# A change to a kernel

A Trainium2 kernel in Tile for eight cores. Each change is traced through the code before it is run; then its result is given, and at the end why.

## The inputs

From the reference program:

~~~python
kernel_name = 'mk_perceiver_d1_seqx_r2_a7460b'
~~~

The reference program's inputs, by name, type and shape, before any split over the cores:

~~~text
x: bfloat16 [32, 32, 512]
ctx_1024: bfloat16 [32, 257, 512]
mask_1x1xSxS2_ff0: bfloat16 [1, 1, 32, 257]
L0_xattn_Wq: bfloat16 [512, 512]
L0_xattn_bq: bfloat16 [512]
L0_xattn_Wk: bfloat16 [512, 512]
L0_xattn_bk: bfloat16 [512]
L0_xattn_Wv: bfloat16 [512, 512]
L0_xattn_bv: bfloat16 [512]
L0_xattn_Wo: bfloat16 [512, 512]
L0_xattn_bo: bfloat16 [512]
L0_attn_Wqkv: bfloat16 [1536, 512]
L0_attn_bqkv: bfloat16 [1536]
L0_attn_Wproj: bfloat16 [512, 512]
L0_attn_bproj: bfloat16 [512]
L0_attn_qn_w: bfloat16 [32]
L0_attn_kn_w: bfloat16 [32]
L0_ffn_mix_kernel: bfloat16 [3, 512]
L0_ffn_W1: bfloat16 [9, 512, 128]
L0_ffn_b1: bfloat16 [9, 128]
L0_ffn_W2: bfloat16 [9, 128, 512]
L0_ffn_b2: bfloat16 [9, 512]
L0_ffn_Wo1: bfloat16 [512, 128]
L0_ffn_bo1: bfloat16 [128]
L0_ffn_Wo2: bfloat16 [128, 9]
L0_ffn_bo2: bfloat16 [9]
L0_ffn_gamma: bfloat16 [512]
L0_ffn_beta: bfloat16 [512]
~~~

## The kernel

This version passes the check below.

~~~python
from contextlib import ExitStack
import concourse.bass as bass
from concourse import mybir
from concourse.replica_groups import CoreAddress, get_dma_mask_from_physical, logical_to_physical_core_id as physical
F32 = mybir.dt.float32
BF = mybir.dt.bfloat16
HF = mybir.dt.float16
ALU = mybir.AluOpType
ACTF = mybir.ActivationFunctionType
AX = mybir.AxisListType
CORES = ("core_a", "core_b", "hbm")
def input_shard_spec():
    return {"x": (CORES, None, None), "ctx_1024": (CORES, None, None)}
def kernel(tc, ins, outs):
    nc = tc.nc
    out = outs[0]
    x_in = ins["x"][:, :, :].rearrange("b s d -> (b s) d")
    ctx_in = ins["ctx_1024"][:, :, :].rearrange("b s d -> (b s) d")
    NB, NK = 4, 257
    SC = 1.0 / (32.0 ** 0.5)
    TB = [0, 256, 512, 756]
    OFF = [0, 1, 2, 15]
    E = mybir.EngineType
    with (
        tc.sbuf_pool(name="const", bufs=1) as cp,
        tc.sbuf_pool(name="work", bufs=1) as wp,
        tc.psum_pool(name="ps", bufs=1) as pp,
        tc.manual_schedule(engines={E.PE, E.DVE, E.Activation, E.Pool, E.SP}),
        ExitStack() as stack,
    ):
        BUFS = {"X": 2, "A": 4, "S": 2}
        phase = ExitStack()
        pools = {"X": pp, "S": pp}
        for t_ in "XXSS":
            pp.tile([128, 512], F32, name="ps" + t_, tag=t_, bufs=2)
        def next_phase():
            phase.close()
            pools["A"] = phase.enter_context(tc.psum_pool(name="psa", bufs=1))
        next_phase()
        stack.callback(phase.close)
        def ps(tag, shape=(128, 512), dt=F32):
            return pools[tag].tile(list(shape), dt, name="ps" + tag, tag=tag, bufs=BUFS[tag])
        mm = nc.tensor.matmul
        act = nc.scalar.activation
        ts = nc.vector.tensor_scalar
        tt = nc.vector.tensor_tensor
        C = cp.tile
        ctxT = [C([128, 4, 272], BF, name=f"ctxT{b}") for b in range(NB)]
        def load_ctx(b):
            nc.sync.dma_start_transpose(out=ctxT[b][:], in_=ctx_in[TB[b]:TB[b] + 272, :])
        def load_T(name, cols=512, key=None, r0=0):
            t = C([128, 4, cols], BF, name=name)
            nc.sync.dma_start_transpose(out=t[:], in_=ins[key][r0:r0 + cols, :])
            return t
        x_sb = C([128, 512], BF, name="x_sb")
        rows1 = C([128, 128], BF, name="rows1")
        rows2 = C([128, 128], BF, name="rows2")
        brow = C([128, 528], BF, name="brow")
        mask_sb = C([128, NK], BF, name="mask_sb")
        r4 = lambda k: ins[k][:].rearrange("(r p) -> r p", p=128)
        warm = C([128, 512], BF, name="warm")
        nc.vector.memset(warm[:], 0.0)
        nc.vector.memset(rows1[:], 0.0)
        every = [C([128, 7, 256], BF, name=f"every{h}") for h in range(2)]
        for h in range(2):
            nc.vector.memset(every[h][:], 0.0)
        wkT = C([128, 4, 512], BF, name="wkT")
        load_ctx(0)
        nc.sync.dma_start_transpose(out=wkT[:, :, 0:256], in_=ins["L0_xattn_Wk"][0:256, :])
        nc.sync.dma_start_transpose(out=wkT[:, :, 256:512], in_=ins["L0_xattn_Wk"][256:512, :])
        nc.scalar.preload_act_table_set("natural_log_exp_and_others")
        nc.scalar.dma_start(out=x_sb[:], in_=x_in)
        nc.scalar.dma_start(out=rows1[0:4, :], in_=r4("L0_xattn_bq"))
        nc.scalar.dma_start(out=rows1[4:8, :], in_=r4("L0_xattn_bk"))
        nc.scalar.dma_start(out=rows1[8:12, :], in_=r4("L0_xattn_bv"))
        mask2 = ins["mask_1x1xSxS2_ff0"][0, 0, :, :]
        nc.scalar.dma_start(out=mask_sb[:], in_=mask2.unsqueeze(0).to_broadcast([4, 32, NK]))
        load_ctx(1)
        wqT = load_T("wqT", key="L0_xattn_Wq")
        load_ctx(2)
        load_ctx(3)
        wvT = load_T("wvT", key="L0_xattn_Wv")
        woT = load_T("woT", key="L0_xattn_Wo")
        def load_nat(name, key):
            t = C([128, 4, 512], BF, name=name)
            nc.sync.dma_start(out=t[:], in_=ins[key][:, :].rearrange("(o p) d -> p o d", p=128))
            return t
        woN = load_nat("woN", "L0_xattn_Wo")
        wkT2 = load_T("wkT2", key="L0_attn_Wqkv", r0=512)
        ident = C([128, 128], F32, name="ident")
        nc.gpsimd.memset(ident[:], 0.0)
        nc.gpsimd.affine_select(out=ident[:], in_=ident[:], compare_op=ALU.not_equal, fill=1.0, base=0,
                                pattern=[[-1, 128]], channel_multiplier=1)
        idb = C([128, 128], BF, name="idb")
        nc.gpsimd.tensor_copy(idb[:], ident[:])
        idh = C([128, 128], HF, name="idh")
        nc.gpsimd.tensor_copy(idh[:], ident[:])
        eps6 = C([128, 1], F32, name="eps6")
        nc.gpsimd.memset(eps6[:], 1e-6)
        eps5 = C([128, 1], F32, name="eps5")
        nc.gpsimd.memset(eps5[:], 1e-5)
        bdq = C([128, NB, 4, 4, 32], HF, name="bdq")
        nc.gpsimd.memset(bdq[:, 0:1], 0.0)
        nc.gpsimd.memset(rows2[:], 0.0)
        nc.gpsimd.memset(brow[:], 0.0)
        nc.gpsimd.memset(bdq[:, 1:4], 0.0)
        nmask = C([128, NK], F32, name="nmask")
        nc.gpsimd.tensor_scalar(nmask[:], mask_sb[:], -1.0, None, ALU.mult)
        nc.gpsimd.dma_start(out=rows2[0:12, :], in_=r4("L0_attn_bqkv"))
        nc.gpsimd.dma_start(out=rows2[12:21, :], in_=ins["L0_ffn_b1"][:, :])
        nc.gpsimd.dma_start(out=rows2[21:22, :], in_=r4("L0_ffn_bo1"))
        for r, k in ((22, "L0_attn_qn_w"), (23, "L0_attn_kn_w")):
            nc.gpsimd.dma_start(out=rows2[r:r + 1, :], in_=ins[k][:].rearrange("(o u d) -> o u d", o=1, u=1).to_broadcast([1, 4, 32]))
        nc.gpsimd.dma_start(out=rows2[24:36, :], in_=ins["L0_ffn_mix_kernel"][:, :].rearrange("j (c p) -> (j c) p", p=128))
        nc.gpsimd.dma_start(out=brow[0:9, 0:512], in_=ins["L0_ffn_b2"][:, :])
        nc.gpsimd.dma_start(out=brow[9:10, 0:512], in_=ins["L0_xattn_bo"][:].rearrange("(o d) -> o d", o=1))
        nc.gpsimd.dma_start(out=brow[10:11, 0:512], in_=ins["L0_attn_bproj"][:].rearrange("(o d) -> o d", o=1))
        nc.gpsimd.dma_start(out=brow[11:12, 512:521], in_=ins["L0_ffn_bo2"][:].rearrange("(o d) -> o d", o=1))
        bqr = C([1, 1536], BF, name="bqr")
        nc.gpsimd.dma_start(out=bqr[:], in_=ins["L0_attn_bqkv"][:].rearrange("(o d) -> o d", o=1))
        ones = C([128, 128], HF, name="ones")
        nc.gpsimd.memset(ones[:], 1.0)
        bones = C([128, 4, 32], BF, name="bones")
        nc.gpsimd.memset(bones[:], 1.0)
        nc.gpsimd.affine_select(out=bones[:], in_=bones[:], compare_op=ALU.is_ge, fill=0.0, base=0,
                                pattern=[[-32, 4], [0, 32]], channel_multiplier=1)
        nc.gpsimd.affine_select(out=bones[:], in_=bones[:], compare_op=ALU.is_ge, fill=0.0, base=31,
                                pattern=[[32, 4], [0, 32]], channel_multiplier=-1)
        qsel = C([128, 4, 32], HF, name="qsel")
        nc.gpsimd.tensor_tensor(qsel[:, 0:1, :], idh[:, 0:32].unsqueeze(1), idh[:, 32:64].unsqueeze(1), ALU.add)
        nc.gpsimd.tensor_tensor(qsel[:, 0:1, :], qsel[:, 0:1, :], idh[:, 64:96].unsqueeze(1), ALU.add)
        nc.gpsimd.tensor_tensor(qsel[:, 0:1, :], qsel[:, 0:1, :], idh[:, 96:128].unsqueeze(1), ALU.add)
        nc.gpsimd.tensor_copy(qsel[:, 1:4, :], qsel[:, 0:1, :].to_broadcast([128, 3, 32]))
        sel910 = C([128, 1], HF, name="sel910")
        nc.gpsimd.tensor_tensor(sel910[:], idh[:, 9:10], idh[:, 10:11], ALU.add)
        sb_ = C([16, 4], HF, name="sb_")
        i16 = idh[0:16, 0:16].rearrange("p (b j) -> p b j", j=4)
        nc.gpsimd.tensor_tensor(sb_[:], i16[:, :, 0], i16[:, :, 1], ALU.add)
        nc.gpsimd.tensor_tensor(sb_[:], sb_[:], i16[:, :, 2], ALU.add)
        nc.gpsimd.tensor_tensor(sb_[:], sb_[:], i16[:, :, 3], ALU.add)
        yT = C([128, 4, NB, 34], HF, name="yT")
        onesm = C([128, 128], BF, name="onesm")
        nc.gpsimd.memset(onesm[:], 1.0 / 512)
        def bias_mm(o, rows, r, n=4, w=128, stop=False):
            mm(o, lhsT=rows[:], rhs=idh[:, r:r + n].unsqueeze(2).to_broadcast([128, n, w]), start=True, stop=stop,
               skip_group_check=True)
        def brow_mm(o, r, cols, start, src=None):
            mm(o, lhsT=idh[:, r:r + 1].to_broadcast([128, 128]), rhs=(src or brow)[:, cols], start=start, stop=False,
               skip_group_check=True)
        clT = C([128, 4, 4, 4], BF, name="clT")
        for b in range(NB):
            nc.gpsimd.tensor_copy(clT[:, :, b, :], ctxT[b][:, :, OFF[b] + 256:OFF[b] + 257].to_broadcast([128, 4, 4]))
        junk = C([128, 512], HF, name="junk")
        def mean_act(m_, i, src):
            act(junk[:], src, ACTF.Copy, scale=1.0 / 512, accum_out=m_[:, i:i + 1])
        def centre(t, c, src, m_, i):
            nc.gpsimd.tensor_tensor(t, src, m_[:, i:i + 1].to_broadcast([128, 512]), ALU.subtract)
        brc = C([128, 512], HF, name="brc")
        woC = C([128, 4, 512], HF, name="woC")
        wpC = C([128, 4, 512], HF, name="wpC")
        wom = C([128, 4], F32, name="wom")
        wpm = C([128, 4], F32, name="wpm")
        def w_mean(wN, m_, copy=nc.vector.tensor_copy, p=None):
            p = ps("S", (128, 4)) if p is None else p
            for c in range(4):
                for o in range(4):
                    mm(p[:, c:c + 1], lhsT=wN[:, o, c * 128:(c + 1) * 128], rhs=onesm[:, 0:1], start=(o == 0), stop=(o == 3))
            copy(m_[:, 0:4], p[:])
        pw = ps("X")
        for _ in range(48):
            mm(pw[:, 0:86], lhsT=warm[:, 0:128], rhs=warm[:, 0:86], start=True, stop=True)
        st = wp.tile([128, 6], F32, name="st")
        nc.vector.bn_stats(st[:], x_sb[:])
        mv = wp.tile([128, 2], F32, name="mv")
        nc.vector.bn_aggr(mv[:], st[:])
        lv = wp.tile([128, 1], F32, name="lv")
        act(lv[:], mv[:, 1:2], ACTF.Ln, bias=eps5[:])
        rs = wp.tile([128, 1], F32, name="rs")
        act(rs[:], lv[:], ACTF.Exp, scale=-0.5)
        xn = wp.tile([128, 512], HF, name="xn")
        ts(xn[:], x_sb[:], mv[:, 0:1], rs[:], ALU.subtract, ALU.mult)
        pR = ps("S", (128, 16), BF)
        nc.tensor.transpose(pR[:], rows1[0:16, :], idb[0:16, 0:16])
        par1 = C([128, 12], F32, name="par1")
        nc.vector.tensor_copy(par1[:], pR[:, 0:12])
        kT = [C([128, 4, 258], HF, name=f"kT{b}") for b in range(NB)]
        def k_mm(b, g):
            p = ps("A", (128, NK))
            for c in range(4):
                mm(p[:], lhsT=wkT[:, c, g * 128:(g + 1) * 128], rhs=ctxT[b][:, c, OFF[b]:OFF[b] + NK],
                   start=(c == 0), stop=(c == 3))
            return p
        def k_evac(b, g, p, eng):
            if eng == "act":
                act(kT[b][:, g, 0:NK], p[:], ACTF.Identity, bias=par1[:, 4 + g:5 + g])
            else:
                ts(kT[b][:, g, 0:NK], p[:], par1[:, 4 + g:5 + g], None, ALU.add)
        for g in range(4):
            k_evac(0, g, k_mm(0, g), "act" if g < 3 else "dve")
        pxn = ps("S", (128, 4, 128), HF)
        for c in range(4):
            nc.tensor.transpose(pxn[:, c, :], xn[:, c * 128:(c + 1) * 128], idh[:])
        xnT = wp.tile([128, 4, 128], HF, name="xnT")
        nc.vector.tensor_copy(xnT[:], pxn[:])
        for g in range(4):
            k_evac(1, g, k_mm(1, g), "act" if g % 2 == 0 else "dve")
        xc = C([128, 512], HF, name="xc")
        ts(xc[:], x_sb[:], mv[:, 0:1], None, ALU.subtract)
        pq = ps("S", (128, 4, 128))
        for g in range(4):
            for c in range(4):
                mm(pq[:, g, :], lhsT=wqT[:, c, g * 128:(g + 1) * 128], rhs=xnT[:, c, :], start=(c == 0), stop=(c == 3))
        qT = wp.tile([128, 4, 128], HF, name="qT")
        tt(qT[:], pq[:], par1[:, 0:4].unsqueeze(2).to_broadcast([128, 4, 128]), ALU.add)
        for j in range(4):
            r = slice(32 * j, 32 * j + 32)
            ts(bdq[r, :, :, j, :].rearrange("p b g q -> p g b q"),
               qT[r, :, :].rearrange("p g (b q) -> p g b q", b=4), -SC, None, ALU.mult)
        rsum = C([128, NB, 4], F32, name="rsum")
        rinv = C([128, NB, 4], F32, name="rinv")
        nmax = C([128, NB, 4], F32, name="nmax")
        P = [C([128, 4, 258], HF, name=f"P{b}") for b in range(NB)]
        Apl = C([128, 4, 16], HF, name="Apl")
        def s_block(b, g):
            p = ps("SX"[g % 2], (128, NK))
            mm(p[:], lhsT=bdq[:, b, g, :, :].rearrange("p j q -> p (j q)"), rhs=kT[b][:, g, 0:NK], start=True, stop=True)
            sm = wp.tile([128, NK], F32, name="sm", bufs=4)
            nc.vector.tensor_tensor_reduce(out=sm[:], in0=p[:], in1=nmask[:], scale=1.0, scalar=3.0e38,
                                           op0=ALU.add, op1=ALU.min, accum_out=nmax[:, b, g:g + 1])
            act(P[b][:, g, 0:NK], sm[:], ACTF.Exp, bias=nmax[:, b, g:g + 1], scale=-1.0, accum_out=rsum[:, b, g:g + 1])
        PT = [C([128, 4, 2, 128], HF, name=f"PT{b}") for b in range(NB)]
        Pn = [C([128, 4, 256], HF, name=f"Pn{b}") for b in range(3)]
        Pl = C([128, NB, 4], HF, name="Pl")
        def s_norm(b):
            nc.vector.reciprocal(rinv[:, b, :], rsum[:, b, :])
            if b < 3:
                nc.gpsimd.tensor_tensor(Pn[b][:], P[b][:, :, 0:256], rinv[:, b, :].unsqueeze(2).to_broadcast([128, 4, 256]), ALU.mult)
            else:
                for g in range(4):
                    ts(P[b][:, g, 0:256], P[b][:, g, 0:256], rinv[:, b, g:g + 1], None, ALU.mult)
            mul = nc.gpsimd.tensor_tensor if b < 3 else tt
            mul(Pl[:, b, :].unsqueeze(2), P[b][:, :, 256:257], rinv[:, b, :].unsqueeze(2), ALU.mult)
            mul(Apl[:, :, 4 * b:4 * b + 4], Pl[:, b, :].unsqueeze(2).to_broadcast([128, 4, 4]),
                bones[:, :, 0:1].rearrange("p j o -> p o j").to_broadcast([128, 4, 4]), ALU.mult)
        V = [C([128, 2, 512], HF, name=f"V{b}") for b in range(NB)]
        def v_mm(b, h):
            p = ps("A")
            for c in range(4):
                mm(p[:], lhsT=ctxT[b][:, c, OFF[b] + h * 128:OFF[b] + (h + 1) * 128], rhs=wvT[:, c, :],
                   start=(c == 0), stop=(c == 3))
            return p
        def v_block(b, h, eng):
            p = v_mm(b, h)
            if eng == "act":
                nc.scalar.copy(V[b][:, h, :], p[:])
            elif eng == "dve":
                nc.vector.tensor_copy(V[b][:, h, :], p[:])
            else:
                nc.gpsimd.tensor_copy(V[b][:, h, :], p[:])
        def k_block(b, g, eng):
            k_evac(b, g, k_mm(b, g), eng)
        k_block(2, 0, "act")
        k_block(2, 1, "act")
        k_block(2, 2, "act")
        k_block(2, 3, "dve")
        s_block(0, 0)
        s_block(0, 1)
        k_block(3, 0, "act")
        s_block(0, 2)
        k_block(3, 1, "dve")
        s_block(0, 3)
        k_block(3, 2, "act")
        s_block(1, 0)
        brm = C([128, 1], F32, name="brm")
        mean_act(brm, 0, brow[:, 0:512])
        centre(brc[:], 0, brow[:, 0:512], brm, 0)
        k_block(3, 3, "dve")
        s_block(1, 1)
        pR2_ = ps("S", (128, 128), BF)
        nc.tensor.transpose(pR2_[:], rows2[:], idb[:])
        par = C([128, 36], F32, name="par")
        nc.vector.tensor_copy(par[:], pR2_[:, 0:36])
        wqk = C([128, 1], F32, name="wqk")
        nc.vector.tensor_tensor(wqk[:], par[:, 22:23], par[:, 23:24], ALU.mult)
        nc.vector.tensor_scalar(wqk[:], wqk[:], SC, None, ALU.mult)
        v_block(0, 0, "act")
        s_block(1, 2)
        s_norm(0)
        nc.sync.dma_start_transpose(out=PT[0][:].rearrange("p g h t -> p (g h) t"), in_=Pn[0][:].rearrange("p g k -> p (g k)"))
        wqT2 = load_T("wqT2", key="L0_attn_Wqkv", r0=0)
        v_block(0, 1, "dve")
        s_block(1, 3)
        s_block(2, 0)
        w_mean(woN, wom)
        v_block(1, 0, "act")
        s_block(2, 1)
        s_norm(1)
        nc.sync.dma_start_transpose(out=PT[1][:].rearrange("p g h t -> p (g h) t"), in_=Pn[1][:].rearrange("p g k -> p (g k)"))
        v_block(1, 1, "act")
        s_block(2, 2)
        s_block(2, 3)
        v_block(2, 0, "act")
        s_block(3, 0)
        s_norm(2)
        nc.sync.dma_start_transpose(out=PT[2][:].rearrange("p g h t -> p (g h) t"), in_=Pn[2][:].rearrange("p g k -> p (g k)"))
        wvT2 = load_T("wvT2", key="L0_attn_Wqkv", r0=1024)
        wpN = load_nat("wpN", "L0_attn_Wproj")
        wpT = load_T("wpT", key="L0_attn_Wproj")
        wo1 = C([128, 4, 128], BF, name="wo1")
        nc.sync.dma_start(out=wo1[:], in_=ins["L0_ffn_Wo1"][:, :].rearrange("(c p) m -> p c m", p=128))
        wo2 = C([128, 9], BF, name="wo2")
        nc.sync.dma_start(out=wo2[:], in_=ins["L0_ffn_Wo2"][:, :])
        w2 = C([128, 9, 512], BF, name="w2")
        nc.sync.dma_start(out=w2[:], in_=ins["L0_ffn_W2"][:, :, :].rearrange("e m d -> m e d"))
        w1 = C([128, 9, 4, 128], BF, name="w1")
        nc.sync.dma_start(out=w1[:], in_=ins["L0_ffn_W1"][:, :, :].rearrange("e (c p) m -> p e c m", p=128))
        def bc(name, ap, n):
            t = C([128, n], BF, name=name)
            nc.sync.dma_start(out=t[:], in_=ap.rearrange("(o d) -> o d", o=1).to_broadcast([128, n]))
            return t
        gam_bc = bc("gam_bc", ins["L0_ffn_gamma"][:], 512)
        bet_bc = bc("bet_bc", ins["L0_ffn_beta"][:], 512)
        for c in range(4):
            centre(woC[:, c, :], c, woT[:, c, :], wom, c)
        s_block(3, 1)
        v_block(2, 1, "dve")
        s_block(3, 2)
        s_block(3, 3)
        p = ps("A", (128, 4, 16))
        for g in range(4):
            for c in range(4):
                mm(p[:, g, :], lhsT=wvT[:, c, g * 128:(g + 1) * 128], rhs=clT[:, c, :, :].rearrange("p b j -> p (b j)"),
                   start=(c == 0), stop=(c == 3))
        VT = C([128, 4, 16], HF, name="VT")
        tt(VT[:].rearrange("p g (b j) -> p (g b) j", j=4), p[:].rearrange("p g (b j) -> p (g b) j", j=4),
           bones[:, :, 0].unsqueeze(1).to_broadcast([128, 16, 4]), ALU.mult)
        v_block(3, 0, "act")
        s_norm(3)
        p = ps("A", (16, 4, 128), HF)
        for g in range(4):
            nc.tensor.transpose(p[:, g, :], VT[:, g, :], idh[:])
        VL = C([16, 512], HF, name="VL")
        v_block(3, 1, "act")
        nc.vector.tensor_copy(VL[:], p[:].rearrange("p g d -> p (g d)"))
        def o_block(b):
            for g in range(4):
                for j in range(4):
                    col = slice((4 * g + j) * 32, (4 * g + j) * 32 + 32)
                    q = slice(32 * j, 32 * j + 32)
                    for h in range(2):
                        mm(pO[g // 2][q, g % 2, b, :], lhsT=V[b][:, h, col], rhs=PT[b][:, g, h, q], start=False,
                           stop=(b == 3 and h == 1), skip_group_check=True)
        pX = [ps("X", (128, 2, 128)) for _ in range(2)]
        def resid_bias(r, start):
            for g in range(4):
                mm(pX[g // 2][:, g % 2, :], lhsT=brc[:, g * 128:(g + 1) * 128], rhs=idh[:, r:r + 1].to_broadcast([128, 128]),
                   start=(start and g % 2 == 0), stop=False, skip_group_check=True)
        for i in range(2):
            p = ps("A", (128, 2, 2, 128), HF)
            for g in range(2):
                for h in range(2):
                    nc.tensor.transpose(p[:, g, h, :], P[3][:, 2 * i + g, h * 128:(h + 1) * 128], idh[:])
            (nc.scalar.copy if i == 1 else nc.vector.tensor_copy)(PT[3][:, 2 * i:2 * i + 2], p[:])
        pl = ps("S", (16, 4, 128))
        for g in range(4):
            mm(pl[:, g, :], lhsT=Apl[:, g, :], rhs=qsel[:].rearrange("p b q -> p (b q)"), start=True, stop=True)
        PL = C([16, 4, 128], HF, name="PL")
        tt(PL[:].rearrange("p g (b q) -> p g b q", b=4), pl[:].rearrange("p g (b q) -> p g b q", b=4),
           sb_[:].unsqueeze(1).unsqueeze(3).to_broadcast([16, 4, 4, 32]), ALU.mult)
        pO = [ps("A", (128, 2, NB, 32)) for _ in range(2)]
        for i in range(2):
            bias_mm(pO[i][:].rearrange("p g b q -> p g (b q)"), rows1, 8 + 2 * i, 2)
        o_block(0)
        o_block(1)
        o_block(2)
        dg = C([128, 12, 128], BF, name="dg")
        def diag(j):
            m = par[:, 24 + 4 * j:28 + 4 * j].unsqueeze(2).to_broadcast([128, 4, 128])
            nc.gpsimd.tensor_tensor(dg[:, 4 * j:4 * j + 4, :], idb[:].unsqueeze(1).to_broadcast([128, 4, 128]), m, ALU.mult)
        for j in range(3):
            diag(j)
        iota9 = C([128, 9], mybir.dt.uint32, name="iota9")
        nc.gpsimd.iota(iota9[:], pattern=[[1, 9]], base=0, channel_multiplier=0, allow_small_or_imprecise_dtypes=True)
        oh = C([128, 128], HF, name="oh")
        nc.gpsimd.memset(oh[:], 0.0)
        nc.gpsimd.memset(yT[:], 0.0)
        wo2f = C([128, 9], F32, name="wo2f")
        nc.gpsimd.tensor_copy(wo2f[:], wo2[:])
        for g in range(4):
            mm(pO[g // 2][:, g % 2, :, :].rearrange("p b q -> p (b q)"), lhsT=VL[:, g * 128:(g + 1) * 128], rhs=PL[:, g, :],
               start=False, stop=False, skip_group_check=True)
        o_block(3)
        oT = wp.tile([128, 4, 128], HF, name="oT")
        nc.vector.tensor_copy(oT[:, 0:2, :], pO[0][:].rearrange("p g b q -> p g (b q)"))
        nc.scalar.copy(oT[:, 2:4, :], pO[1][:].rearrange("p g b q -> p g (b q)"))
        resid_bias(9, True)
        for g in range(4):
            mm(pX[g // 2][:, g % 2, :], lhsT=xc[:, g * 128:(g + 1) * 128], rhs=idh[:], start=False, stop=False, skip_group_check=True)
        def resid_T(w, o):
            for c, g in [(c, g) for c in (0, 1) for g in range(4)] + [(c, g) for h in (0, 2) for c in (2, 3) for g in (h, h + 1)]:
                if True:
                    mm(pX[g // 2][:, g % 2, :], lhsT=w[:, c, g * 128:(g + 1) * 128], rhs=o[:, c, :], start=False, stop=(c == 3),
                       skip_group_check=True)
        def norm_scale(nm, fill1, fill2, dt=F32):
            sq = wp.tile([128, 4, 128], BF, name="sq")
            act(sq[:, 0:2, :], pX[0][:], ACTF.Square)
            act(sq[:, 2:4, :], pX[1][:], ACTF.Square)
            fill1(sq)
            p = ps("S", (128, 128))
            for c in range(4):
                mm(p[:], lhsT=onesm[:], rhs=sq[:, c, :], start=(c == 0), stop=(c == 3))
            fill2()
            rb = wp.tile([128, 128], dt, name=nm)
            lb = wp.tile([128, 128], F32, name=nm + "l")
            act(lb[:], p[:], ACTF.Ln, bias=eps5[:])
            act(rb[:], lb[:], ACTF.Exp, scale=-0.5)
            return rb
        resid_T(woC, oT)
        next_phase()
        pk = [ps("A", (128, 2, 128)) for _ in range(2)]
        pq = [ps("A", (128, 2, 128)) for _ in range(2)]
        H2 = (slice(0, 2), slice(2, 4))
        sqk = wp.tile([128, 4, 128], BF, name="sqk")
        sqq = wp.tile([128, 4, 128], BF, name="sqq")
        kb = wp.tile([128, 4, 128], HF, name="kb")
        qw = wp.tile([128, 4, 128], HF, name="qw")
        rk = wp.tile([128, 4, 4, 32], F32, name="rk")
        rq = wp.tile([128, 16], F32, name="rq")
        x1T = wp.tile([128, 4, 128], HF, name="x1T")
        sq = wp.tile([128, 4, 128], BF, name="sq1")
        nc.scalar.copy(x1T[:, 0:2, :], pX[0][:])
        act(sq[:, 2:4, :], pX[1][:], ACTF.Square)
        tt(sq[:, 0:2, :], x1T[:, 0:2, :], x1T[:, 0:2, :], ALU.mult)
        nc.vector.tensor_copy(x1T[:, 2:4, :], pX[1][:])
        def qk_mm(p, w, i, cs):
            for c in cs:
                for g in range(2):
                    col = slice((2 * i + g) * 128, (2 * i + g + 1) * 128)
                    mm(p[i][:, g, :], lhsT=w[:, c, col], rhs=x1T[:, c, :], start=(c == 0 and g == 0), stop=False,
                       skip_group_check=True)
        def qk_bias(p, i, r):
            for g in range(2):
                mm(p[i][:, g, :], lhsT=bqr[0:1, r + (2 * i + g) * 128:r + (2 * i + g + 1) * 128], rhs=std[:], start=False, stop=True,
                   skip_group_check=True)
        def k_sum(i):
            mm(pR2[i][:].rearrange("p g j k -> p (g j) k"), lhsT=bones[:].rearrange("p j i -> p (j i)"),
               rhs=ev32[:].unsqueeze(1).to_broadcast([128, 8, 32]), start=True, stop=False, skip_group_check=True)
            for b in range(NB):
                for j in range(4):
                    mm(pR2[i][32 * b:32 * b + 32, :, j, :], lhsT=bones[:, j, :], rhs=sqk[:, H2[i], 32 * b:32 * b + 32],
                       start=False, stop=True, skip_group_check=True)
        def k_ln(i):
            act(rk[:, H2[i]], pR2[i][:], ACTF.Ln, scale=1.0 / 32)
        def k_exp(i):
            act(rk[:, H2[i]], rk[:, H2[i]], ACTF.Exp, scale=-0.5)
        qk_mm(pq, wqT2, 0, (0, 1))
        qk_mm(pq, wqT2, 1, (0, 1))
        pst = ps("S", (128, 160))
        for c in (2, 3, 0, 1):
            mm(pst[0:1, 0:128], lhsT=onesm[:, 0:1], rhs=sq[:, c, :], start=(c == 2), stop=(c == 1))
        for c in range(4):
            mm(pst[:, 128:129], lhsT=sq[:, c, :], rhs=onesm[:, 0:1], start=(c == 0), stop=(c == 3))
        ls = wp.tile([1, 128], F32, name="ls")
        std = wp.tile([1, 128], HF, name="std")
        act(ls[:], pst[0:1, 0:128], ACTF.Ln, bias=eps5[0:1, :])
        act(std[:], ls[:], ACTF.Exp, scale=0.5)
        lc = wp.tile([128, 1], F32, name="lc")
        rcol = wp.tile([128, 1], F32, name="rcol")
        act(lc[:], pst[:, 128:129], ACTF.Ln, bias=eps5[:])
        act(rcol[:], lc[:], ACTF.Exp, scale=-0.5)
        ev = wp.tile([128, 1], F32, name="ev")
        ts(ev[:], pst[:, 128:129], 1e-5, 1e-6, ALU.add, ALU.mult)
        ev32 = wp.tile([128, 32], BF, name="ev32")
        ts(ev32[:], qsel[:, 0, :], ev[:], 32.0, ALU.mult, ALU.mult)
        qk_mm(pq, wqT2, 0, (2, 3))
        qk_mm(pq, wqT2, 1, (2, 3))
        qk_mm(pk, wkT2, 0, (0, 1))
        for i in range(2):
            qk_bias(pq, i, 0)
            act(sqq[:, H2[i]], pq[i][:], ACTF.Square)
            ts(qw[:, H2[i]], pq[i][:], wqk[:], None, ALU.mult)
        qk_mm(pk, wkT2, 0, (2, 3))
        qk_bias(pk, 0, 512)
        act(sqk[:, H2[0]], pk[0][:], ACTF.Square)
        nc.vector.tensor_copy(kb[:, H2[0]], pk[0][:])
        prq = pst[:, 144:160]
        for g in range(4):
            mm(prq[:, 4 * g:4 * g + 4], lhsT=sqq[:, g, :], rhs=bones[:, :, 0], start=True, stop=True)
        act(rq[:], prq, ACTF.Ln, scale=1.0 / 32, bias=ev[:])
        act(rq[:], rq[:], ACTF.Exp, scale=-0.5)
        qk_mm(pk, wkT2, 1, range(4))
        qk_bias(pk, 1, 512)
        act(sqk[:, H2[1]], pk[1][:], ACTF.Square)
        nc.vector.tensor_copy(kb[:, H2[1]], pk[1][:])
        pR2 = [ps("S", (128, 2, 4, 32)) for _ in range(2)]
        k_sum(0)
        k_ln(0)
        k_sum(1)
        k_exp(0)
        k_ln(1)
        k_exp(1)
        next_phase()
        pS4 = pools["A"].tile([128, 4, 512], F32, name="pS4")
        for g in range(4):
            for j in range(4):
                r = slice(32 * j, 32 * j + 32)
                for b in range(NB):
                    mm(pS4[32 * b:32 * b + 32, j, 32 * g:32 * g + 32], lhsT=qw[r, g, 32 * b:32 * b + 32],
                       rhs=kb[r, g, 32 * b:32 * b + 32], start=True, stop=True, tile_position=(32 * j, 32 * b))
        pv = ps("S")
        mm(pv[:], lhsT=std[:], rhs=bqr[:, 1024:1536], start=True, stop=False)
        for c in range(4):
            mm(pv[:], lhsT=x1T[:, c, :], rhs=wvT2[:, c, :], start=False, stop=(c == 3))
        v2 = wp.tile([128, 512], HF, name="v2")
        act(v2[:], pv[:], ACTF.Copy, scale=rcol[:])
        L = wp.tile([128, 4, 4, 32], F32, name="L")
        Ex = wp.tile([128, 16, 32], HF, name="Ex")
        ExT = wp.tile([128, 16, 32], HF, name="ExT")
        mx2 = wp.tile([128, 16], F32, name="mx2")
        L3 = L[:].rearrange("p g j k -> p (g j) k")
        hh = (slice(0, 8), slice(8, 16))
        def l_mul(i):
            tt(L[:, H2[i]].rearrange("p g j k -> p j g k"), pS4[:, :, 64 * i:64 * i + 64].rearrange("p j (g k) -> p j g k", g=2),
               rq[:, hh[i]].rearrange("p (g j) -> p j g", g=2).unsqueeze(3).to_broadcast([128, 4, 2, 32]), ALU.mult)
        def l_mulk(i, eng):
            eng.tensor_tensor(L[:, H2[i]], L[:, H2[i]], rk[:, H2[i]], ALU.mult)
        def l_max(i):
            nc.vector.tensor_reduce(mx2[:, hh[i]], L3[:, hh[i], :], AX.X, ALU.max)
        def l_exp(i, eng):
            eng.tensor_tensor(L3[:, hh[i], :], L3[:, hh[i], :], mx2[:, hh[i]].unsqueeze(2).to_broadcast([128, 8, 32]), ALU.subtract)
            act(Ex[:, hh[i], :], L3[:, hh[i], :], ACTF.Exp)
        def l_T(i):
            nc.vector.transpose(ExT[:, hh[i], :].rearrange("p h q -> p (h q)"), Ex[:, hh[i], :].rearrange("p h q -> p (h q)"))
        l_mul(0)
        l_mul(1)
        w_mean(wpN, wpm, lambda o, i: act(o, i, ACTF.Copy, scale=-1.0), pS4[:, 3, 508:512])
        l_mulk(0, nc.vector)
        l_mulk(1, nc.gpsimd)
        l_max(0)
        l_max(1)
        l_exp(0, nc.gpsimd)
        l_exp(1, nc.vector)
        l_T(0)
        l_T(1)
        w2s = wp.tile([128, 9], F32, name="w2s")
        w2C = C([128, 9, 512], HF, name="w2C")
        def w2_sum(e0, n):
            nc.vector.tensor_reduce(w2s[:, e0:e0 + n], w2[:, e0:e0 + n, :], AX.X, ALU.add)
        def w2_sum_act(e):
            act(junk[:], w2[:, e, :], ACTF.Copy, accum_out=w2s[:, e:e + 1])
        def w2_scale(e0, n):
            ts(w2s[:, e0:e0 + n], w2s[:, e0:e0 + n], 1.0 / 512, None, ALU.mult)
        def w2_centre(e, pool=False):
            if pool:
                nc.gpsimd.tensor_tensor(w2C[:, e, :], w2[:, e, :], w2s[:, e:e + 1].to_broadcast([128, 512]), ALU.subtract)
            else:
                ts(w2C[:, e, :], w2[:, e, :], w2s[:, e:e + 1], None, ALU.subtract)
        ts(wpC[:, 1, :], wpT[:, 1, :], wpm[:, 1:2], None, ALU.add)
        w2_sum(0, 1)
        for c in (0, 2, 3):
            nc.gpsimd.tensor_tensor(wpC[:, c, :], wpT[:, c, :], wpm[:, c:c + 1].to_broadcast([128, 512]), ALU.add)
        def pe_warm(n):
            p = ps("S")
            for _ in range(n):
                mm(p[:], lhsT=warm[:, 0:128], rhs=warm[:], start=True, stop=True)
        p1 = ps("S")
        def p1_add(w, o, cs, last=False):
            for c in cs:
                mm(p1[:], lhsT=o[:, c, :], rhs=w[:, c, :], start=False, stop=(last and c == 3), skip_group_check=True)
        mm(p1[:], lhsT=idb[:], rhs=x_sb[:], start=True, stop=False, skip_group_check=True)
        mm(p1[:], lhsT=sel910[:].to_broadcast([128, 128]), rhs=brow[:, 0:512], start=False, stop=False, skip_group_check=True)
        p1_add(woT, oT, range(4))
        next_phase()
        pO2 = [pools["A"].tile([128, 16, 64], F32, name="pO2", tag="pO2", bufs=2) for _ in range(2)]
        o2T = wp.tile([128, 4, 128], HF, name="o2T")
        sE = wp.tile([128, 2, NB, 2, 32], F32, name="sE")
        B2 = (slice(0, 2), slice(2, 4))
        s_blk = ((7, 8), (6, 9))
        v_blk = ((5, 10), (4, 11))
        ExT4 = ExT[:].rearrange("p (g j) q -> p g j q", g=4)
        def two(p, bl):
            return p[:, bl[0]:bl[1] + 1:bl[1] - bl[0], :]
        def o2_vals(i):
            for b in range(NB):
                r = slice(32 * b, 32 * b + 32)
                for j in range(4):
                    for g in range(2):
                        h = 4 * (2 * i + g) + j
                        mm(pO2[b // 2][32 * j:32 * j + 32, v_blk[i][b % 2], 32 * g:32 * g + 32], lhsT=v2[r, h * 32:h * 32 + 32],
                           rhs=ExT[r, h, :], start=True, stop=True, tile_position=(32 * b, 32 * j))
        for i in range(2):
            for b in range(NB):
                r = slice(32 * b, 32 * b + 32)
                for j in range(4):
                    mm(pO2[b // 2][32 * j:32 * j + 32, s_blk[i][b % 2], :], lhsT=ones[r, 0:32], rhs=ExT4[r, H2[i], j, :],
                       start=True, stop=True, tile_position=(32 * b, 32 * j))
            for a in range(2):
                act(sE[:, i, B2[a]].rearrange("p b g q -> p b (g q)"), two(pO2[a], s_blk[i]), ACTF.Ln)
            act(sE[:, i], sE[:, i], ACTF.Exp, scale=-1.0)
            o2_vals(i)
        for i in range(2):
            for a in range(2):
                tt(o2T[:, H2[i], 64 * a:64 * a + 64].rearrange("p g (b q) -> p g b q", b=2),
                   two(pO2[a], v_blk[i]).rearrange("p b (g q) -> p g b q", g=2),
                   sE[:, i, B2[a]].rearrange("p b g q -> p g b q"), ALU.mult)
        resid_bias(10, False)
        pe_warm(1)
        for c, g in [(c, g) for c in (0, 1) for g in range(4)] + [(c, g) for h in (0, 2) for c in (2, 3) for g in (h, h + 1)]:
            mm(pX[g // 2][:, g % 2, :], lhsT=wpC[:, c, g * 128:(g + 1) * 128], rhs=o2T[:, c, :], start=False, stop=(c == 3),
               skip_group_check=True)
        next_phase()
        EC = ((0, 2), (2, 3), (5, 4))
        ph = [ps("A", (128, n, 128)) for _, n in EC]
        def fill_c():
            p1_add(wpT, o2T, (1, 2, 3), last=True)
            for (e0, n), p in zip(EC, ph):
                bias_mm(p[:], rows2, 12 + e0, n)
        w2_sum(1, 1)
        w2_scale(0, 2)
        w2_centre(0, True)
        w2_centre(1, True)
        w2_sum(2, 2)
        w2_scale(2, 2)
        w2_centre(2, True)
        rb2 = norm_scale("rb2", lambda sq: p1_add(wpT, o2T, (0,)), fill_c)
        nc.scalar.preload_act_table_set("exp_and_others")
        for c in (0, 2):
            tt(yT[:, c:c + 2, :, 1:33], pX[c // 2][:].rearrange("p c (b s) -> p c b s", b=4),
               rb2[:].rearrange("p (b s) -> p b s", b=4).unsqueeze(1).to_broadcast([128, 2, 4, 32]), ALU.mult)
        w2_centre(3)
        yC = wp.tile([128, 4, 128], HF, name="yC")
        for c in range(4):
            nc.gpsimd.tensor_copy(yC[:, c, :].rearrange("p (b s) -> p b s", b=4), yT[:, c, :, 1:33])
        out4 = out[:, :, :].rearrange("(r b) s d -> (b s) r d", r=8)
        gather = tc.collective(replica_groups=[list(range(8))], shared_outs=[every[0][:], every[1][:]], sems=4)
        cc = stack.enter_context(gather)
        pm = [ps("A", (128, 2, 128)), ps("X", (128, 2, 128))]
        for c in range(4):
            for j in range(3):
                mm(pm[c // 2][:, c % 2, :].rearrange("p (b s) -> p b s", b=4), lhsT=dg[:, 4 * j + c, :], rhs=yT[:, c, :, j:j + 32],
                   start=(j == 0), stop=(j == 2))
        xmT = wp.tile([128, 4, 128], HF, name="xmT")
        nc.vector.tensor_copy(xmT[:, 0:2, :], pm[0][:])
        nc.scalar.copy(xmT[:, 2:4, :], pm[1][:])
        w2_sum_act(4)
        xmL = wp.tile([128, 4, 128], HF, name="xmL")
        for i in range(2):
            tt(xmL[:, H2[i], :], pm[i][:], xmT[:, H2[i], :], ALU.subtract)
        pt = ps("S", (128, 128))
        tT = wp.tile([128, 128], F32, name="tT")
        hs = wp.tile([128, 9, 128], HF, name="hs")
        hm = wp.tile([128, 9, 128], HF, name="hm")
        py = [ps("X", (128, 256)) for _ in range(2)]
        def py_y(i):
            for c in range(2):
                mm(py[i][:, c * 128:(c + 1) * 128], lhsT=yC[:, 2 * i + c, :], rhs=idh[:], start=(c == 0), stop=False, skip_group_check=True)
        py_y(0)
        w2_scale(4, 1)
        w2_centre(4, True)
        w2_sum(5, 1)
        w2_scale(5, 1)
        w2_centre(5, True)
        w2_sum(6, 1)
        w2_scale(6, 1)
        w2_centre(6, True)
        def hidden_mm(k, cs):
            e0, n = EC[k]
            for c in cs:
                for e in range(n):
                    mm(ph[k][:, e, :], lhsT=w1[:, e0 + e, c, :], rhs=xmT[:, c, :], start=False, stop=(c == 3), skip_group_check=True)
        def hidden(k, cs=range(4)):
            hidden_mm(k, cs)
            e0, n = EC[k]
            nc.scalar.copy(hs[:, e0:e0 + n, :], ph[k][:])
        def select(k):
            e0, n = EC[k]
            po = ps("SAA"[k], (128, n, 128))
            for e in range(n):
                mm(po[:, e, :], lhsT=oh[:, e0 + e:e0 + e + 1].to_broadcast([128, 128]), rhs=idh[:], start=True, stop=True)
            tt(hm[:, e0:e0 + n, :], hs[:, e0:e0 + n, :], po[:], ALU.mult)
        def pt_mm(xm, cs, start=False, stop=False):
            for c in cs:
                mm(pt[:], lhsT=wo1[:, c, :], rhs=xm[:, c, :], start=(start and c == 0), stop=(stop and c == 3),
                   skip_group_check=True)
        pt_mm(xmT, (0, 1), start=True)
        hidden_mm(0, (0, 1))
        pt_mm(xmT, (2, 3))
        hidden(0, (2, 3))
        hidden_mm(1, (0, 1))
        pt_mm(xmL, range(4), stop=True)
        act(tT[:], pt[:], ACTF.Tanh, bias=par[:, 21:22])
        hidden(1, (2, 3))
        w2_sum_act(7)
        w2_sum_act(8)
        py_y(1)
        hidden_mm(2, (0,))
        psc = ps("S", (128, 9))
        brow_mm(psc[:], 11, slice(512, 521), True)
        mm(psc[:], lhsT=tT[:], rhs=wo2f[:], start=False, stop=True, skip_group_check=True)
        m8 = wp.tile([128, 8], F32, name="m8")
        i8 = wp.tile([128, 8], mybir.dt.uint32, name="i8")
        nc.vector.max_with_indices(m8[:], i8[:], psc[:])
        tt(oh[:, 0:9], iota9[:], i8[:, 0:1].to_broadcast([128, 9]), ALU.is_equal)
        w2_scale(7, 2)
        w2_centre(7, True)
        w2_centre(8)
        hidden(2, (1, 2, 3))
        select(0)
        select(1)
        select(2)
        def py_mm(i, lhsT, rhs, stop=False):
            mm(py[i][:], lhsT=lhsT, rhs=rhs[:, 256 * i:256 * i + 256], start=False, stop=stop, skip_group_check=True)
        def experts(i, e0, e1):
            for e in range(e0, e1):
                py_mm(i, hm[:, e, :], w2C[:, e, :], e == 8)
        for i in range(2):
            experts(i, 0, 2)
        pT = ps("S", (128, 128), HF)
        nc.tensor.transpose(pT[:], oh[:], idh[:])
        ohT = wp.tile([128, 128], HF, name="ohT")
        nc.scalar.copy(ohT[:], pT[:])
        nc.scalar.preload_act_table_set("natural_log_exp_and_others")
        x2b = C([128, 512], F32, name="x2b")
        tt(x2b[:], p1[:], bet_bc[:], ALU.add)
        for i in range(2):
            experts(i, 2, 5)
        for i in range(2):
            py_mm(i, ohT[:], brc)
        ssq = wp.tile([128, 2], F32, name="ssq")
        for i in range(2):
            experts(i, 5, 9)
            act(junk[:, 0:256], py[i][:], ACTF.Square, accum_out=ssq[:, i:i + 1])
        t1 = wp.tile([128, 512], HF, name="t1")
        v0 = wp.tile([128, 1], F32, name="v0")
        c2 = (slice(0, 256), slice(256, 512))
        for i in range(2):
            tt(t1[:, c2[i]], py[i][:], gam_bc[:, c2[i]], ALU.mult)
            if i == 0:
                ts(v0[:], ssq[:, 0:1], 1.0 / 512, 1e-5, ALU.mult, ALU.add)
        rs = wp.tile([128, 1], F32, name="rs3")
        act(rs[:], ssq[:, 1:2], ACTF.Ln, scale=1.0 / 512, bias=v0[:])
        act(rs[:], rs[:], ACTF.Exp, scale=-0.5)
        res = C([128, 512], BF, name="res")
        for i in range(2):
            nc.vector.scalar_tensor_tensor(res[:, c2[i]], t1[:, c2[i]], rs[:], x2b[:, c2[i]], ALU.mult, ALU.add)
        for arm in tc.SwitchCoreId(engines=[E.Pool], n=128):
            rank = arm.logical % 8
            chip = [physical(arm.logical - rank + r, arm.node_id_4) for r in range(8)]
            masks = [get_dma_mask_from_physical(p, chip[0]) for p in chip]
            if rank == 0:
                cc.wait_entry_barrier(synchronizes=[every[0][:], every[1][:]])
                for h in range(2):
                    for i, (lo, hi) in enumerate(((1, 4), (4, 8))):
                        cc.wait_inc(cc.sems[2 * h + i], sum(bin(m).count("1") for m in masks[lo:hi]),
                                    acquire=[every[h][:, lo - 1:hi - 1, :]])
            else:
                to = CoreAddress.from_physical(chip[0])
                for h in range(2):
                    cc.remote_dma(every[h][:, rank - 1, :], res[:, c2[h]], remote_sem=cc.sems[2 * h + int(rank >= 4)],
                                  pid=to.pnc, routing_id=to.rid, dma_engine_mask=masks[rank])
        nc.sync.dma_start(out=out4[:, 0, :], in_=res[:])
        for h in range(2):
            for lo, hi in ((1, 4), (4, 8)):
                nc.sync.dma_start(out=out4[:, lo:hi, c2[h]], in_=every[h][:, lo - 1:hi - 1, :])
~~~

## The check

Each version is built for the chip and then run in the instruction-level simulator with its race detector on. The run must end, and the outputs must be finite and agree with the reference within bounds. A version can fail by a data race, a semaphore race, a deadlock, NaN or inf, wrong values, a read of memory that it has not written, or a refusal by the build. The simulator fills memory that was never written with NaN and refuses most reads of bytes that still belong to an earlier tile. Tile gives a tile its slot at its first write; tiles of one tag take their slots in the order in which the code first writes them, while other ready work may be reordered; a deadlock over slots is found when the kernel is built.

## Change 1, to the kernel above

~~~diff
--- before.py
+++ after.py
@@ -571,38 +571,33 @@
         mm(p1[:], lhsT=sel910[:].to_broadcast([128, 128]), rhs=brow[:, 0:512], start=False, stop=False, skip_group_check=True)
         p1_add(woT, oT, range(4))
         next_phase()
-        pO2 = [pools["A"].tile([128, 16, 64], F32, name="pO2", tag="pO2", bufs=2) for _ in range(2)]
+        pV = [pools["A"].tile([128, NB, 64], F32, name="pO2", tag="pO2", bufs=4) for _ in range(2)]
+        pD = [pools["A"].tile([128, NB, 64], F32, name="pO2", tag="pO2", bufs=4) for _ in range(2)]
         o2T = wp.tile([128, 4, 128], HF, name="o2T")
-        sE = wp.tile([128, 2, NB, 2, 32], F32, name="sE")
-        B2 = (slice(0, 2), slice(2, 4))
-        s_blk = ((7, 8), (6, 9))
-        v_blk = ((5, 10), (4, 11))
+        sE = wp.tile([128, 2, NB, 64], F32, name="sE")
         ExT4 = ExT[:].rearrange("p (g j) q -> p g j q", g=4)
-        def two(p, bl):
-            return p[:, bl[0]:bl[1] + 1:bl[1] - bl[0], :]
+        def o2_sums(i):
+            for b in range(NB):
+                r = slice(32 * b, 32 * b + 32)
+                for j in range(4):
+                    mm(pD[i][32 * j:32 * j + 32, b, :], lhsT=ones[r, 0:32], rhs=ExT4[r, H2[i], j, :],
+                       start=True, stop=True, tile_position=(32 * b, 32 * j))
+            act(sE[:, i], pD[i][:], ACTF.Ln)
+            act(sE[:, i], sE[:, i], ACTF.Exp, scale=-1.0)
         def o2_vals(i):
             for b in range(NB):
                 r = slice(32 * b, 32 * b + 32)
                 for j in range(4):
                     for g in range(2):
                         h = 4 * (2 * i + g) + j
-                        mm(pO2[b // 2][32 * j:32 * j + 32, v_blk[i][b % 2], 32 * g:32 * g + 32], lhsT=v2[r, h * 32:h * 32 + 32],
+                        mm(pV[i][32 * j:32 * j + 32, b, 32 * g:32 * g + 32], lhsT=v2[r, h * 32:h * 32 + 32],
                            rhs=ExT[r, h, :], start=True, stop=True, tile_position=(32 * b, 32 * j))
-        for i in range(2):
-            for b in range(NB):
-                r = slice(32 * b, 32 * b + 32)
-                for j in range(4):
-                    mm(pO2[b // 2][32 * j:32 * j + 32, s_blk[i][b % 2], :], lhsT=ones[r, 0:32], rhs=ExT4[r, H2[i], j, :],
-                       start=True, stop=True, tile_position=(32 * b, 32 * j))
-            for a in range(2):
-                act(sE[:, i, B2[a]].rearrange("p b g q -> p b (g q)"), two(pO2[a], s_blk[i]), ACTF.Ln)
-            act(sE[:, i], sE[:, i], ACTF.Exp, scale=-1.0)
-            o2_vals(i)
-        for i in range(2):
-            for a in range(2):
-                tt(o2T[:, H2[i], 64 * a:64 * a + 64].rearrange("p g (b q) -> p g b q", b=2),
-                   two(pO2[a], v_blk[i]).rearrange("p b (g q) -> p g b q", g=2),
-                   sE[:, i, B2[a]].rearrange("p b g q -> p g b q"), ALU.mult)
+            tt(o2T[:, H2[i]].rearrange("p g (b q) -> p g b q", b=NB), pV[i][:].rearrange("p b (g q) -> p g b q", g=2),
+               sE[:, i].rearrange("p b (g q) -> p g b q", g=2), ALU.mult)
+        o2_sums(0)
+        o2_sums(1)
+        o2_vals(0)
+        o2_vals(1)
         resid_bias(10, False)
         pe_warm(1)
         for c, g in [(c, g) for c in (0, 1) for g in range(4)] + [(c, g) for h in (0, 2) for c in (2, 3) for g in (h, h + 1)]:
@@ -621,13 +616,11 @@
         w2_centre(1, True)
         w2_sum(2, 2)
         w2_scale(2, 2)
-        w2_centre(2, True)
         rb2 = norm_scale("rb2", lambda sq: p1_add(wpT, o2T, (0,)), fill_c)
         nc.scalar.preload_act_table_set("exp_and_others")
         for c in (0, 2):
             tt(yT[:, c:c + 2, :, 1:33], pX[c // 2][:].rearrange("p c (b s) -> p c b s", b=4),
                rb2[:].rearrange("p (b s) -> p b s", b=4).unsqueeze(1).to_broadcast([128, 2, 4, 32]), ALU.mult)
-        w2_centre(3)
         yC = wp.tile([128, 4, 128], HF, name="yC")
         for c in range(4):
             nc.gpsimd.tensor_copy(yC[:, c, :].rearrange("p (b s) -> p b s", b=4), yT[:, c, :, 1:33])
@@ -656,12 +649,12 @@
                 mm(py[i][:, c * 128:(c + 1) * 128], lhsT=yC[:, 2 * i + c, :], rhs=idh[:], start=(c == 0), stop=False, skip_group_check=True)
         py_y(0)
         w2_scale(4, 1)
+        w2_centre(3, True)
         w2_centre(4, True)
-        w2_sum(5, 1)
-        w2_scale(5, 1)
+        w2_centre(2)
+        w2_sum(5, 2)
+        w2_scale(5, 2)
         w2_centre(5, True)
-        w2_sum(6, 1)
-        w2_scale(6, 1)
         w2_centre(6, True)
         def hidden_mm(k, cs):
             e0, n = EC[k]
@@ -691,7 +684,6 @@
         act(tT[:], pt[:], ACTF.Tanh, bias=par[:, 21:22])
         hidden(1, (2, 3))
         w2_sum_act(7)
-        w2_sum_act(8)
         py_y(1)
         hidden_mm(2, (0,))
         psc = ps("S", (128, 9))
@@ -701,9 +693,8 @@
         i8 = wp.tile([128, 8], mybir.dt.uint32, name="i8")
         nc.vector.max_with_indices(m8[:], i8[:], psc[:])
         tt(oh[:, 0:9], iota9[:], i8[:, 0:1].to_broadcast([128, 9]), ALU.is_equal)
-        w2_scale(7, 2)
+        w2_scale(7, 1)
         w2_centre(7, True)
-        w2_centre(8)
         hidden(2, (1, 2, 3))
         select(0)
         select(1)
@@ -720,6 +711,9 @@
         ohT = wp.tile([128, 128], HF, name="ohT")
         nc.scalar.copy(ohT[:], pT[:])
         nc.scalar.preload_act_table_set("natural_log_exp_and_others")
+        w2_sum(8, 1)
+        w2_scale(8, 1)
+        w2_centre(8)
         x2b = C([128, 512], F32, name="x2b")
         tt(x2b[:], p1[:], bet_bc[:], ALU.add)
         for i in range(2):
~~~

### Trace

1. The hunks, in order.
 - Hunk 1: tag `pO2` goes from 2 tiles of `[128, 16, 64]` to 4 tiles of `[128, NB, 64]` (`pV[0..1]`, `pD[0..1]`). `sE` is reshaped. The block tables `s_blk` and `v_blk` go. The sums for both halves now come before the values, and the two multiplies per half become one.
 - Hunk 2: `w2_centre(2, True)` and `w2_centre(3)` leave the `norm_scale` region.
 - Hunk 3: they return as `w2_centre(3, True)` and `w2_centre(2)`. Sums and scales of experts 5 and 6 are merged.
 - Hunks 4 to 6: expert 8's sum moves from ScalarE to VectorE, after `ohT`; its scale and centre move with it.

2. PSUM space and slots. Before: 16*64*4 = 4096 B per tile, two banks, two tiles, so four banks. After: 4*64*4 = 1024 B, padded to one 2 KiB bank, four slots, so four banks. The tags X and S hold the other four. The four tiles each take one slot at first write (`pD[0]`, `pD[1]`, `pV[0]`, `pV[1]`) and none waits for another's release. That the `tile()` calls name `pV` first does not matter. Space and slots close.

3. Shapes. `act(sE[:, i], pD[i][:], ACTF.Ln)` is [128,4,64] on both sides. In the multiply, `o2T[:, H2[i]]` viewed as p g b q is [128,2,4,32]; `pV[i]` split as `(g q)` with g=2 gives [128,2,4,32]; `sE[:, i]` gives the same. Column `64`-wide block b holds g*32+q for both sums and values, because for the sums `ExT4[r, H2[i], j, :]` streams g then q, and the values are written at `32 * g:32 * g + 32`. Only one input of the multiply is in PSUM. The values are arithmetically right.

4. Accumulate flags. Every sum and value matmul has `start=True, stop=True`. A later `start` in the same bank and quadrant clears only bits, not data, and nothing accumulates here. No partial sum is lost.

5. Which array tiles write which bank? The sums use `tile_position=(32 * b, 32 * j)`: row tile b, column tile j, output quadrant j. Old destination: `pO2[b // 2][..., s_blk[i][b % 2], :]`.
 - A bank holds 8 blocks of 256 B. For i=0, b=0: tile 0 block 7, first bank. b=1: tile 0 block 8, second bank. b=2: tile 1 block 7. b=3: tile 1 block 8.
 - For i=1 the blocks are 6 and 9; for the values they are 5/10 and 4/11. In every case b even lands in blocks 0-7 and b odd in blocks 8-15.
 - So the old code gives each row tile b its own bank, for all four uses. The odd numbering exists to achieve that.

6. New destination: `pD[i][32 * j:32 * j + 32, b, :]`. For i=0, all of b=0..3 fall in the one bank of `pD[0]`, at byte offsets 0, 256, 512, 768.
 - First trips: b=0, j=0..3, row tile 0, quadrants 0 to 3. Next trip: b=1, j=0, row tile 32, quadrant 0, same bank. Middle: b=2, row tile 64. Last: b=3, j=3, row tile 96, quadrant 3, still the same bank.
 - `pD[1]` and `pV[0]`, `pV[1]` repeat this.

7. Is anything ordering those writes? All are TensorE instructions issued in sequence. The Trainium skill's TensorE page says that matmuls on distinct row groups run concurrently, with starts about 4 ns apart; b=1, j=0 follows b=0, j=0 by four instructions, about 16 ns, while each streams 64 columns (over 26 ns at 2.4 GHz) plus the drain. The two are in flight together.
 - In-order completion of matmuls does not separate their accesses: the Trainium skill's PSUM page states that different row tiles may not access the same PSUM bank at the same time, that software must synchronise them, and that two such writes into one bank and quadrant raise a collision, or give silently wrong sums at small widths.
 - Does Tile add a wait? Two TensorE instructions get queue order only, which is enough except across row tiles; one remedy there is a separate PSUM tile per row tile. The new code gives one PSUM tile to four row tiles, and no line between b and b+1 inserts a wait. Disjoint columns do not help, since the conflict is by bank.

8. Contrast with the `pS4` scores, unchanged: `tile_position=(32 * j, 32 * b)` writes `pS4[..., j, ...]`, 512 fp32 per j, so one bank per row tile j. That obeys the rule; the suspicion does not spread there.

9. Engine against engine. The Ln reads `pD[0]` while TensorE writes `pD[1]`, another bank. The multiply of half 0 reads `pV[0]` while half 1 goes to `pV[1]`. Tile's tracked dependencies order reads after writes. This closes.

10. The w2 moves. `w2_sum(2, 2)` and `w2_scale(2, 2)` precede both moved centres, and `experts(i, 2, 5)` comes later. Expert 4 has `w2_sum_act(4)` before `w2_scale(4, 1)`. `w2_sum(5, 2)` fills columns 5 and 6 before their scale. Expert 7 keeps its ScalarE sum, then `w2_scale(7, 1)`. Expert 8: `w2_sum(8, 1)`, `w2_scale(8, 1)`, `w2_centre(8)` all precede `experts(i, 5, 9)`. Each column is written and scaled once before use. The ones on Pool touch only SBUF. This closes.

11. Weighing. Space, shapes, flags and the w2 chain hold. The one fault is in `o2_sums` and `o2_vals`: four row tiles write a single bank with nothing between them. It does not depend on a rare schedule, as the matmuls are back to back. Arithmetic would otherwise agree, so the expected first failure is the race detector reporting unordered TensorE writes in one PSUM bank at `pD[0]`, between b=0 and b=1.

Verdict before the run: it fails with a data race (chance of passing: 7 in 100).

### Result

The version failed with a data race.

~~~text
concourse.bass_interp.WorkerRaceCondition: Worker process crashed during simulation: 1 (exit code 1), 2 (exit code 1), 3 (exit code 1), 4 (exit code 1), 5 (exit code 1), 6 (exit code 1), 7 (exit code 1), 8 (exit code 1)
Worker 1 raised bass_rust.PsumBankConflict: PSUM bank conflict (core 0): PE WRITE(pO2_1117) and the earlier PE WRITE(pO2_1117) both use PSUM bank 4, partitions 0-31, and nothing orders them: the earlier instruction is PE instruction #1132 and engine PE is only synchronized with PE instructions through #1118. PSUM collision: two Tensor Engine matmuls from different row tiles (stationary operands at SBUF partitions 0 and 32, tiling mode 32x32) write the same PSUM bank quadrant (partitions 0-31 and 0-31) without ordering. The PE array runs different row tiles of one tiling mode concurrently; on t [cut]
Prior Instruction I-1121 :  PE Matmult wait:S[DVE_88]>=73 out=[dt.float32@pO2_1117_set:[[256, 32], [1, 64]]] in=[dt.float16@ExT_1066_set:[[512, 32], [128, 2], [1, 32]], dt.float16@ones_183_set:[[128, 32], [1, 32]]] start_tensor_calc=True stop_tensor_calc=True tile_size=(32, 32) tile_position=(0, 0) ldweights=False  layer=timed_kernel
Current Instruction I-1125 :  PE Matmult out=[dt.float32@pO2_1117_set+64:[[256, 32], [1, 64]]] in=[dt.float16@ExT_1066_set+16384:[[512, 32], [128, 2], [1, 32]], dt.float16@ones_183_set+4096:[[128, 32], [1, 32]]] start_tensor_calc=True stop_tensor_calc=True tile_size=(32, 32) tile_position=(32, 0) ldweights=False  layer=timed_kernel
Prior Instruction Traceback:
File "kernel.py", line 597, in kernel
o2_sums(0)
File "kernel.py", line 583, in o2_sums
mm(pD[i][32 * j:32 * j + 32, b, :], lhsT=ones[r, 0:32], rhs=ExT4[r, H2[i], j, :],
~~~

## Trying a fix

Steps 5 to 7 found it. `pO2_1117` is `pD[0]`: I-1121 is b=0, j=0 at position (0, 0); I-1125, four later, is b=1 at (32, 0), offset `+64`, both in bank 4, partitions 0-31. Every b needs its own bank, for `pV` too; one four-bank tile keeps the merged operations.

~~~diff
--- before.py
+++ after.py
@@ -572,6 +572,7 @@
         p1_add(woT, oT, range(4))
         next_phase()
-        pV = [pools["A"].tile([128, NB, 64], F32, name="pO2", tag="pO2", bufs=4) for _ in range(2)]
-        pD = [pools["A"].tile([128, NB, 64], F32, name="pO2", tag="pO2", bufs=4) for _ in range(2)]
+        pO2 = pools["A"].tile([128, NB, 512], F32, name="pO2")
+        pD = [pO2[:, :, 64 * i:64 * i + 64] for i in range(2)]
+        pV = [pO2[:, :, 128 + 64 * i:192 + 64 * i] for i in range(2)]
         o2T = wp.tile([128, 4, 128], HF, name="o2T")
         sE = wp.tile([128, 2, NB, 64], F32, name="sE")
@@ -581,7 +582,7 @@
                 r = slice(32 * b, 32 * b + 32)
                 for j in range(4):
-                    mm(pD[i][32 * j:32 * j + 32, b, :], lhsT=ones[r, 0:32], rhs=ExT4[r, H2[i], j, :],
+                    mm(pO2[32 * j:32 * j + 32, b, 64 * i:64 * i + 64], lhsT=ones[r, 0:32], rhs=ExT4[r, H2[i], j, :],
                        start=True, stop=True, tile_position=(32 * b, 32 * j))
-            act(sE[:, i], pD[i][:], ACTF.Ln)
+            act(sE[:, i], pD[i], ACTF.Ln)
             act(sE[:, i], sE[:, i], ACTF.Exp, scale=-1.0)
         def o2_vals(i):
@@ -591,7 +592,7 @@
                     for g in range(2):
                         h = 4 * (2 * i + g) + j
-                        mm(pV[i][32 * j:32 * j + 32, b, 32 * g:32 * g + 32], lhsT=v2[r, h * 32:h * 32 + 32],
+                        mm(pO2[32 * j:32 * j + 32, b, 128 + 64 * i + 32 * g:160 + 64 * i + 32 * g], lhsT=v2[r, h * 32:h * 32 + 32],
                            rhs=ExT[r, h, :], start=True, stop=True, tile_position=(32 * b, 32 * j))
-            tt(o2T[:, H2[i]].rearrange("p g (b q) -> p g b q", b=NB), pV[i][:].rearrange("p b (g q) -> p g b q", g=2),
+            tt(o2T[:, H2[i]].rearrange("p g (b q) -> p g b q", b=NB), pV[i].rearrange("p b (g q) -> p g b q", g=2),
                sE[:, i].rearrange("p b (g q) -> p g b q", g=2), ALU.mult)
         o2_sums(0)
~~~

Index b now steps 512 fp32, one whole bank, so all sums and values of row tile b stay in bank b. The tile fills the four banks that `pS4` filled before. Halves now share banks, so TensorE writes must wait for the Ln or multiply of the other half; Tile tracks this within one tensor. The four-bank strided reads resemble `l_mul`. The remaining risk is a second fault hidden behind the first, in the moved `w2` work. Chance of passing: 88 in 100.

The patched version passed the check.

The run confirms that one bank per row tile, for sums and values alike, clears the conflict, and that the moved `w2` work passes with it; the patched version was not run on a chip. The patch cures the fault. It gives up the separate tile per half: the sums of half 1 share banks with the Ln of half 0 and must wait for it, as the values of half 0 must for the Ln of half 1 and the values of half 1 for the multiply of half 0.

## Why change 1 failed

The rule comes from the Trainium skill's PSUM page: different row tiles may not write one bank at the same time, and software must order them. Before the change, `s_blk` and `v_blk` with `pO2[b // 2]` gave each `b` its own bank. The fault is real on a chip too: for such writes into one bank and quadrant the page measures error 1004 from four fp32 columns up, and each matmul of the sums writes 64 columns, each of the values 32.

The trace in hindsight. Steps 6 and 7 decided it, after step 5 had worked out what the old block numbers were for. Their counts hold: 64 columns of 4 B put the four `b` at byte offsets 0, 256, 512 and 768 of one bank, and 64 columns at 2.4 GHz take 26.7 ns against about 16 ns of start offset.

The result settles the question in step 7 about a wait added by Tile: the message says that nothing orders the pair. Step 6 also named `pV`; the run stopped before reaching it, so its conflict was not shown by a run. The patched version gives the values one bank per `b` as well. No step rested on left-out lines.

To carry over. When a change repacks the PSUM output of matmuls with `tile_position`, work out the bank and quadrant that each row tile writes: different row tiles of one tiling mode that write the same quadrant need different banks or an explicit order, even if their columns are disjoint. Odd-looking block indices in the old code may be what kept them apart.
